# Cross-attention with layer norms, then a top-2 mixture-of-experts feed-forward block

A Trainium2 kernel in raw Bass, and a series of changes to it. Each change is traced through the code, then its result is given.

The kernel works on 2048 tokens of width 256 in 8 chunks of 256, with one hand-written instruction stream per engine and semaphores as the only ordering between streams. In the attention phase the vector engine takes statistics of a chunk of `x_sb`, GPSIMD turns them into `rstd1` and `nmr1`, the scalar engine normalises into `h_sb`, and the tensor engine transposes, projects, scores and weighs; the next chunk is prepared while the current one is attended. Each stream prepares chunk 0 in a preamble, runs the middle chunks in a `Fori` loop and the last after it, and it waits for counts that grow by a fixed step per chunk. Single buffers such as `st1`, `mv1`, `rstd1` and the PSUM bank `b_t` are reused every chunk, so each rewrite needs a wait, direct or through another engine, that covers the previous reader. A second phase runs the gated experts chunk by chunk and stores `y_sb`.

## The inputs

The reference program's inputs, by name, type and shape:

~~~text
x: float32 [32, 64, 256]
ctx_2048: float32 [32, 64, 256]
mask_BxS2_ik0: int32 [32, 64]
L0_xattn_Wq: float32 [256, 256]
L0_xattn_bq: float32 [256]
L0_xattn_Wk: float32 [256, 256]
L0_xattn_bk: float32 [256]
L0_xattn_Wv: float32 [256, 256]
L0_xattn_bv: float32 [256]
L0_xattn_Wo: float32 [256, 256]
L0_xattn_bo: float32 [256]
L0_xattn_ln_gamma: float32 [256]
L0_xattn_ln_beta: float32 [256]
L0_xattn_residual_scale: float32 []
L0_ffn_gate_w: float32 [8, 256]
L0_ffn_wd: float32 [8, 64, 256]
L0_ffn_bd: float32 [8, 64]
L0_ffn_wu: float32 [8, 256, 64]
L0_ffn_bu: float32 [8, 256]
L0_ffn_ws_d: float32 [64, 256]
L0_ffn_bs_d: float32 [64]
L0_ffn_ws_u: float32 [256, 64]
L0_ffn_bs_u: float32 [256]
~~~

## The kernel

This version passes the check below.

~~~python
import numpy as np
import concourse.bass as bass
from concourse import mybir
from contextlib import ExitStack
B, S, H = 32, 64, 256
NH, HD = 16, 16
NE, BOT = 8, 64
TOK = B * S
P = 128
KT = H // P
CH = 256
NCH = TOK // CH
TPC = CH // P
BPC = CH // S
PAIRS = NH // 2
PPH = PAIRS // KT
PM = NE * BOT // P
SG = BOT + NE
LN_EPS = 1e-5
SUM_EPS = 1e-8
SCORE_SCALE = 1.0 / float(np.sqrt(HD))
E_HI = float(np.exp(50.0))
E_LO = float(np.exp(-50.0))
RES_MAX = 0.3
C_BQ, C_BK, C_BV, C_BD, C_BS, C_N = 0, KT, 2 * KT, 3 * KT, 3 * KT + PM, 3 * KT + PM + 1
def xattn_moe(nc, x, ctx_t, mask_t, wq, wk, wv, wo, bo, gamma, beta, rscale, vecs,
              wdn, wsg, wup, wsu, bu, bsu, ident_d, sel_d, out):
    f32 = mybir.dt.float32
    ALU = mybir.AluOpType
    ACT = mybir.ActivationFunctionType
    es = ExitStack()
    with es:
        def sb(name, shape, dt=f32):
            return es.enter_context(nc.sbuf_tensor(name, shape, dt))
        def sem(name):
            return es.enter_context(nc.semaphore(name))
        wq_sb, wk_sb, wo_sb = sb("wq_sb", [P, KT, H]), sb("wk_sb", [P, KT, H]), sb("wo_sb", [P, KT, H])
        wv_sb = sb("wv_sb", [P, KT, 2, P])
        bo_sb, gamma_sb, beta_sb = sb("bo_sb", [P, H]), sb("gamma_sb", [P, H]), sb("beta_sb", [P, H])
        vec_sb = sb("vec_sb", [P, C_N])
        wdn_sb = sb("wdn_sb", [P, KT, NE * BOT])
        wsg_sb = sb("wsg_sb", [P, KT, SG])
        wup_sb = sb("wup_sb", [P, PM, H])
        w5_sb = sb("w5_sb", [SG + 1, H])
        ident = sb("ident", [P, P])
        wobv_sb = sb("wobv_sb", [P, H])
        sel_sb = sb("sel_sb", [SG, PM, P])
        ones_bd = sb("ones_bd", [P, 32])
        neg_half, base_e = sb("neg_half", [P, TPC]), sb("base_e", [P, TPC])
        iota = sb("iota", [P, NE])
        mask_i = sb("mask_i", [P, B], mybir.dt.int32)
        mask_f = sb("mask_f", [P, B])
        e_cap = sb("e_cap", [P, B])
        rs_in, rs, rs2 = sb("rs_in", [P, 1]), sb("rs", [P, 1]), sb("rs2", [P, 1])
        x_sb = sb("x_sb", [P, NCH * TPC * H])
        y_sb = sb("y_sb", [P, NCH * TPC * H])
        ctx_sb = sb("ctx_sb", [P, KT, CH])
        st1, mv1 = sb("st1", [P, TPC, 6]), sb("mv1", [P, TPC, 2])
        ve1, rstd1 = sb("ve1", [P, TPC]), sb("rstd1", [P, TPC])
        nm1, nmr1 = sb("nm1", [P, TPC]), sb("nmr1", [P, TPC])
        h_sb = sb("h_sb", [P, TPC, H])
        ht_sb = sb("ht_sb", [P, KT, CH])
        qt_sb, kt_sb = sb("qt_sb", [P, KT, CH]), sb("kt_sb", [P, KT, CH])
        qbd = sb("qbd", [P, 2, KT, 2, PPH, CH])
        vbd = sb("vbd", [P, BPC, PAIRS, 2, HD])
        e_sb = sb("e_sb", [P, 2, PAIRS * S])
        p_sb = sb("p_sb", [P, BPC, KT, PPH, S])
        rden = sb("rden", [P, KT * CH])
        ctxn = sb("ctxn", [P, KT, CH])
        u_sb = sb("u_sb", [P, TPC, H])
        sto, mvo = sb("sto", [P, TPC, 6]), sb("mvo", [P, TPC, 2])
        veo, pwo = sb("veo", [P, TPC]), sb("pwo", [P, TPC])
        mean_o, coef_d = sb("mean_o", [P, NCH * TPC]), sb("coef_d", [P, NCH * TPC])
        st2, mv2 = sb("st2", [P, TPC, 6]), sb("mv2", [P, TPC, 2])
        ve2, nm2 = sb("ve2", [P, TPC]), sb("nm2", [P, TPC])
        rstd2, nmr2 = sb("rstd2", [P, NCH * TPC]), sb("nmr2", [P, NCH * TPC])
        h2_sb = sb("h2_sb", [P, TPC, H])
        h2t_sb = sb("h2t_sb", [P, KT, CH])
        g_sb, gc_sb = sb("g_sb", [P, PM, CH]), sb("gc_sb", [P, PM, CH])
        hs_sb = sb("hs_sb", [P, CH])
        lg_sb = sb("lg_sb", [SG, CH])
        lt_sb, m8 = sb("lt_sb", [P, TPC, NE]), sb("m8", [P, TPC, NE])
        i8 = sb("i8", [P, TPC, NE], mybir.dt.uint32)
        eq0, eq1 = sb("eq0", [P, TPC, NE]), sb("eq1", [P, TPC, NE])
        w0, w1 = sb("w0", [P, TPC, NE]), sb("w1", [P, TPC, NE])
        comb = sb("comb", [P, TPC, NE])
        dl, e2 = sb("dl", [P, TPC]), sb("e2", [P, TPC])
        s12, r1, r2 = sb("s12", [P, TPC]), sb("r1", [P, TPC]), sb("r2", [P, TPC])
        banks = [es.enter_context(nc.psum_tensor(f"bank{n}", [P, 512], f32)) for n in range(8)]
        b_t, b_q, b_k, b_s, b_pv, b_den, b_o = (banks[0], banks[1], banks[2], banks[3:5], banks[5],
                                                banks[6], banks[7])
        b_t2, b_sg, b_gt, b_d, b_bc, b_u = banks[0], banks[1], banks[2], banks[3:5], banks[5:7], banks[7]
        x0_in, x1_in, xr_in = sem("x0_in"), sem("x1_in"), sem("xr_in")
        ident_in, wq_in, wk_in, wv_in, vec_in = (sem("ident_in"), sem("wq_in"), sem("wk_in"),
                                                 sem("wv_in"), sem("vec_in"))
        mask_in, attn_w_in, ffn_w_in, iota_in = (sem("mask_in"), sem("attn_w_in"), sem("ffn_w_in"),
                                                 sem("iota_in"))
        ctx_in, qbd_in, stored = sem("ctx_in"), sem("qbd_in"), sem("stored")
        zeros_set, pool_const, ones_set, hs_ones, cap_set, rs_set = (
            sem("zeros_set"), sem("pool_const"), sem("ones_set"), sem("hs_ones"), sem("cap_set"),
            sem("rs_set"))
        stats1_raw, stats1, p_ve1, p_pw1, coef1 = (sem("stats1_raw"), sem("stats1"), sem("p_ve1"),
                                                   sem("p_pw1"), sem("coef1"))
        p_nm1, p_nm2, mvo_free = sem("p_nm1"), sem("p_nm2"), sem("mvo_free")
        bias_psum, bias_ready = sem("bias_psum"), sem("bias_ready")
        h_ready, t_psum, ht_ready = sem("h_ready"), sem("t_psum"), sem("ht_ready")
        q_psum, k_psum, v_psum = sem("q_psum"), sem("k_psum"), sem("v_psum")
        qt_ready, kt_ready, vbd_ready = sem("qt_ready"), sem("kt_ready"), sem("vbd_ready")
        s_psum, e_ready, p_ready = sem("s_psum"), sem("e_ready"), sem("p_ready")
        den_psum, rden_ready, ctxn_ready, o_psum = (sem("den_psum"), sem("rden_ready"),
                                                    sem("ctxn_ready"), sem("o_psum"))
        t_ready, statso_raw, statso = sem("t_ready"), sem("statso_raw"), sem("statso")
        p_veo, p_pwo, xb_ready, coef_o = sem("p_veo"), sem("p_pwo"), sem("xb_ready"), sem("coef_o")
        u_ready, y_ready, stats2_raw, stats2 = (sem("u_ready"), sem("y_ready"), sem("stats2_raw"),
                                                sem("stats2"))
        p_ve2, p_pw2, coef2 = sem("p_ve2"), sem("p_pw2"), sem("coef2")
        h2_ready, t2_psum, h2t_ready = sem("h2_ready"), sem("t2_psum"), sem("h2t_ready")
        sg_psum, lg_ready, lt_psum, lt_ready = (sem("sg_psum"), sem("lg_ready"), sem("lt_psum"),
                                                sem("lt_ready"))
        m8_ready, i8_ready, dl_ready, e2_ready, eq_ready = (sem("m8_ready"), sem("i8_ready"),
                                                            sem("dl_ready"), sem("e2_ready"),
                                                            sem("eq_ready"))
        s12_ready, r1_ready, r2_ready, w_ready, comb_ready = (sem("s12_ready"), sem("r1_ready"),
                                                              sem("r2_ready"), sem("w_ready"),
                                                              sem("comb_ready"))
        ct_psum, ct_ready, hs_ready = sem("ct_psum"), sem("ct_ready"), sem("hs_ready")
        d_psum, bc_psum, g_ready, gc_ready = sem("d_psum"), sem("bc_psum"), sem("g_ready"), sem("gc_ready")
        u_psum, out_ready = sem("u_psum"), sem("out_ready")
        def tile(buf, c, t):
            return buf[:, bass.ds((c * TPC + t) * H, H)]
        def chunk(buf, c):
            return buf[:, bass.ds(c * TPC * H, TPC * H)]
        def held(engine, value):
            return value if isinstance(value, int) else engine.snap(engine.to_reg(value))
        def wait_alone(engine, signal, value, passed):
            engine.wait_ge(passed, 1)
            engine.wait_ge(signal, value)
        block = es.enter_context(nc.Block())
        @block.sync
        def _(sp):
            def load_ctx(c):
                src = ctx_t[0] if isinstance(c, int) and c == 0 else ctx_t[bass.ds(c, 1)]
                if not (isinstance(c, int) and c == 0):
                    src = src.rearrange("a p k t -> (a p) k t")
                nc.sync.dma_start(ctx_sb[:, :, :], src).then_inc(ctx_in, 16)
            def spread_q(c, slot):
                sp.wait_ge(qt_ready, c + 1)
                for par in range(2):
                    for j in range(PPH):
                        r = HD * (2 * j + par)
                        nc.sync.dma_start(qbd[r:r + HD, slot, :, par, j, :],
                                          qt_sb[r:r + HD, :, :]).then_inc(qbd_in, 16)
            xv = x.rearrange("(n p) d -> p n d", p=P)
            xs = x_sb[:, :].rearrange("p (n d) -> p n d", d=H)
            nc.sync.dma_start(xs[:, 0:TPC], xv[:, 0:TPC]).then_inc(x0_in, 16)
            nc.sync.dma_start(ident[:, :], ident_d[:, 0:P]).then_inc(ident_in, 16)
            nc.sync.dma_start(wq_sb[:, :, :], wq).then_inc(wq_in, 16)
            load_ctx(0)
            nc.sync.dma_start(xs[:, TPC:2 * TPC], xv[:, TPC:2 * TPC]).then_inc(x1_in, 16)
            sp.wait_ge(zeros_set, 1)
            spread_q(0, 0)
            nc.sync.dma_start(xs[:, 2 * TPC:], xv[:, 2 * TPC:]).then_inc(xr_in, 16)
            nc.sync.dma_start(iota[:, :], ident_d[:, P:P + NE]).then_inc(iota_in, 16)
            for dst, src in ((wdn_sb[:, :, :], wdn), (wsg_sb[:, :, :], wsg), (wup_sb[:, :, :], wup),
                             (w5_sb[0:BOT, :], wsu), (w5_sb[BOT:SG, :], bu), (w5_sb[SG:SG + 1, :], bsu),
                             (sel_sb[BOT:SG, :, :], sel_d)):
                nc.sync.dma_start(dst, src).then_inc(ffn_w_in, 16)
            def prepare(c, slot):
                sp.wait_ge(v_psum, c)
                load_ctx(c)
                spread_q(c, slot)
            sp.wait_ge(zeros_set, 2)
            with nc.sync.Fori(1, NCH - 1, 2) as i:
                prepare(i, 1)
                prepare(i + 1, 0)
            prepare(NCH - 1, 1)
            with nc.sync.Fori(0, NCH) as j:
                sp.wait_ge(out_ready, j + 1)
                nc.sync.dma_start(out[bass.ds(j * CH, CH), :].rearrange("(t p) d -> p t d", p=P),
                                  chunk(y_sb, j).rearrange("p (t d) -> p t d", d=H)).then_inc(stored, 16)
            sp.wait_ge(stored, 16 * NCH)
        @block.tensor
        def _(pe):
            def matmul(o, w, m, first=True, last=True):
                return nc.tensor.matmul(o, w, m, start=first, stop=last)
            def transpose_h(c):
                pe.wait_ge(h_ready, c + 1)
                for k in range(KT):
                    for t in range(TPC):
                        o = k * CH + t * P
                        done = nc.tensor.transpose(b_t[:, o:o + P], h_sb[:, t, k * P:(k + 1) * P],
                                                   ident[:, :])
                done.then_inc(t_psum, 1)
            def project(dst, w, m_sb, done_sem):
                for m in range(KT):
                    for k in range(KT):
                        done = matmul(dst[:, m * CH:(m + 1) * CH], w[:, k, m * P:(m + 1) * P],
                                      m_sb[:, k, :], k == 0, k == KT - 1)
                done.then_inc(done_sem, 1)
            def values(c):
                for b in range(BPC):
                    for k in range(KT):
                        for par in range(2):
                            done = matmul(b_t[S * par:S * par + S, b * P:(b + 1) * P],
                                          ctx_sb[:, k, b * S:(b + 1) * S], wv_sb[:, k, par, :],
                                          k == 0, k == KT - 1)
                done.then_inc(v_psum, 1)
            def scores(b, slot):
                for hf in range(KT):
                    for par in range(2):
                        done = matmul(b_s[b % 2][S * par:S * par + S, hf * 256:(hf + 1) * 256],
                                      kt_sb[:, hf, b * S:(b + 1) * S],
                                      qbd[:, slot, hf, par, :, b * S:(b + 1) * S])
                done.then_inc(s_psum, 1)
            def weigh(c, b):
                pe.wait_ge(p_ready, BPC * c + b + 1)
                for hf in range(KT):
                    for j in range(PPH):
                        matmul(b_pv[32 * j:32 * j + 32, (hf * BPC + b) * S:(hf * BPC + b + 1) * S],
                               vbd[:, b, hf * PPH + j, :, :], p_sb[:, b, hf, j, :])
            def denominators(c):
                for j in range(PPH):
                    for hf in range(KT):
                        done = matmul(b_den[32 * j:32 * j + 32, hf * CH:(hf + 1) * CH], ones_bd[:, :],
                                      p_sb[:, :, hf, j, :])
                done.then_inc(den_psum, 1)
            def project_out(c):
                pe.wait_ge(ctxn_ready, c + 1)
                for t in range(TPC):
                    for k in range(KT):
                        done = matmul(b_o[:, t * H:(t + 1) * H], ctxn[:, k, t * P:(t + 1) * P],
                                      wo_sb[:, k, :], k == 0, k == KT - 1)
                done.then_inc(o_psum, 1)
            def queries(c):
                pe.wait_ge(ht_ready, c + 1)
                project(b_q, wq_sb, ht_sb, q_psum)
            def keys_values(c):
                pe.wait_ge(ctx_in, 16 * (c + 1))
                project(b_k, wk_sb, ctx_sb, k_psum)
                values(c)
            def attend(c, slot, prev, nxt):
                pe.wait_ge(qbd_in, 16 * 2 * PPH * (c + 1))
                pe.wait_ge(kt_ready, c + 1)
                scores(0, slot)
                scores(1, slot)
                if nxt:
                    transpose_h(c + 1)
                if prev:
                    project_out(c - 1)
                if nxt:
                    queries(c + 1)
                pe.wait_ge(vbd_ready, c + 1)
                weigh(c, 0)
                scores(2, slot)
                weigh(c, 1)
                scores(3, slot)
                weigh(c, 2)
                weigh(c, 3)
                denominators(c)
                if nxt:
                    keys_values(c + 1)
            def bias_through_wo():
                for k in range(KT):
                    done = matmul(b_o[:, 0:H], vec_sb[:, C_BV + k:C_BV + k + 1].broadcast_to([P, P]),
                                  wo_sb[:, k, :], k == 0, k == KT - 1)
                done.then_inc(bias_psum, 1)
            def transpose_h2(c):
                pe.wait_ge(h2_ready, c + 1)
                for k in range(KT):
                    for t in range(TPC):
                        o = k * CH + t * P
                        done = nc.tensor.transpose(b_t2[:, o:o + P], h2_sb[:, t, k * P:(k + 1) * P],
                                                   ident[:, :])
                done.then_inc(t2_psum, 1)
            def shared_and_gates(c):
                pe.wait_ge(h2t_ready, c + 1)
                for k in range(KT):
                    done = matmul(b_sg[0:SG, 0:CH], wsg_sb[:, k, :], h2t_sb[:, k, :], k == 0, k == KT - 1)
                done.then_inc(sg_psum, 1)
            def logits_to_tokens(c):
                wait_alone(pe, lg_ready, c + 1, t_psum)
                for t in range(TPC):
                    done = nc.tensor.transpose(b_gt[:, CH + t * NE:CH + (t + 1) * NE],
                                               lg_sb[BOT:SG, t * P:(t + 1) * P], ident[BOT:SG, BOT:SG])
                done.then_inc(lt_psum, 1)
            def combine_to_rows(c):
                pe.wait_ge(comb_ready, c + 1)
                for t in range(TPC):
                    done = nc.tensor.transpose(b_gt[0:NE, t * P:(t + 1) * P], comb[:, t, :], ident[:, :])
                done.then_inc(ct_psum, 1)
            def down(c, half):
                for q in range(2):
                    m = 2 * half + q
                    for k in range(KT):
                        done = matmul(b_d[half][:, q * CH:(q + 1) * CH], wdn_sb[:, k, m * P:(m + 1) * P],
                                      h2t_sb[:, k, :], k == 0, k == KT - 1)
                done.then_inc(d_psum, 1)
            def broadcast_combine(c):
                pe.wait_ge(ct_ready, c + 1)
                for half in range(2):
                    for q in range(2):
                        done = matmul(b_bc[half][:, q * CH:(q + 1) * CH], sel_sb[BOT:SG, 2 * half + q, :],
                                      hs_sb[BOT:SG, :])
                    done.then_inc(bc_psum, 1)
            def up(c, t):
                tok = slice(t * P, (t + 1) * P)
                matmul(b_u[:, t * H:(t + 1) * H], hs_sb[0:SG + 1, tok], w5_sb[:, :], True, False)
                for m in range(PM):
                    if t == 0 and m % 2 == 0:
                        pe.wait_ge(gc_ready, 2 * c + m // 2 + 1)
                    done = matmul(b_u[:, t * H:(t + 1) * H], gc_sb[:, m, tok], wup_sb[:, m, :],
                                  False, m == PM - 1)
                return done
            def mix(c, prev, nxt):
                down(c, 0)
                combine_to_rows(c)
                if nxt:
                    transpose_h2(c + 1)
                down(c, 1)
                broadcast_combine(c)
                pe.wait_ge(hs_ready, c + 1)
                if nxt:
                    shared_and_gates(c + 1)
                if prev:
                    pe.wait_ge(out_ready, c)
                up(c, 0)
                if nxt:
                    logits_to_tokens(c + 1)
                up(c, 1).then_inc(u_psum, 1)
            pe.wait_ge(ident_in, 16)
            transpose_h(0)
            pe.wait_ge(wq_in, 16)
            queries(0)
            pe.wait_ge(wk_in, 16)
            pe.wait_ge(wv_in, 16)
            keys_values(0)
            pe.wait_ge(ones_set, 2)
            attend(0, 0, False, True)
            pe.wait_ge(vec_in, 16)
            pe.wait_ge(attn_w_in, 16 * 4)
            bias_through_wo()
            pe.wait_ge(bias_ready, 1)
            with nc.tensor.Fori(1, NCH - 1, 2) as i:
                attend(i, 1, True, True)
                attend(i + 1, 0, True, True)
            attend(NCH - 1, 1, True, False)
            pe.wait_ge(ffn_w_in, 16 * 7)
            transpose_h2(0)
            shared_and_gates(0)
            logits_to_tokens(0)
            project_out(NCH - 1)
            pe.wait_ge(t_ready, NCH)
            mix(0, False, True)
            with nc.tensor.Fori(1, NCH - 1) as j:
                mix(j, True, True)
            mix(NCH - 1, True, False)
        @block.scalar
        def _(act):
            def normalise(c):
                act.wait_ge(coef1, c + 1)
                for t in range(TPC):
                    done = nc.scalar.activation(h_sb[:, t, :], tile(x_sb, c, t), ACT.Identity,
                                                bias=nmr1[:, t:t + 1], scale=rstd1[:, t:t + 1])
                done.then_inc(h_ready, 1)
            def take_ht(c):
                act.wait_ge(t_psum, c + 1)
                nc.scalar.activation(ht_sb[:, :, :].rearrange("p k t -> p (k t)"), b_t[:, :],
                                     ACT.Copy).then_inc(ht_ready, 1)
            def take_q(c):
                act.wait_ge(q_psum, c + 1)
                for m in range(KT):
                    done = nc.scalar.activation(qt_sb[:, m, :], b_q[:, m * CH:(m + 1) * CH], ACT.Identity,
                                                bias=vec_sb[:, C_BQ + m:C_BQ + m + 1])
                done.then_inc(qt_ready, 1)
            def take_kv(c):
                act.wait_ge(k_psum, c + 1)
                for m in range(KT):
                    done = nc.scalar.activation(kt_sb[:, m, :], b_k[:, m * CH:(m + 1) * CH], ACT.Identity,
                                                bias=vec_sb[:, C_BK + m:C_BK + m + 1])
                done.then_inc(kt_ready, 1)
                act.wait_ge(v_psum, c + 1)
                for par in range(2):
                    r = slice(S * par, S * par + S)
                    done = nc.scalar.activation(vbd[r, :, :, par, :].rearrange("p b q d -> p (b q) d"),
                                                b_t[r, :].rearrange("p (b d) -> p b d", d=HD), ACT.Copy)
                done.then_inc(vbd_ready, 1)
            def exp(c, b):
                act.wait_ge(s_psum, BPC * c + b + 1)
                nc.scalar.activation(e_sb[:, b % 2, :], b_s[b % 2][:, :], ACT.Exp,
                                     scale=SCORE_SCALE).then_inc(e_ready, 1)
            def attend(c, nxt):
                exp(c, 0)
                if nxt:
                    normalise(c + 1)
                exp(c, 1)
                if nxt:
                    take_ht(c + 1)
                    take_q(c + 1)
                exp(c, 2)
                exp(c, 3)
                if nxt:
                    take_kv(c + 1)
            def normalise2(c):
                act.wait_ge(coef2, c + 1)
                for t in range(TPC):
                    done = nc.scalar.activation(h2_sb[:, t, :], tile(y_sb, c, t), ACT.Identity,
                                                bias=nmr2[:, bass.ds(c * TPC + t, 1)],
                                                scale=rstd2[:, bass.ds(c * TPC + t, 1)])
                done.then_inc(h2_ready, 1)
            def take_h2t(c):
                act.wait_ge(t2_psum, c + 1)
                nc.scalar.activation(h2t_sb[:, :, :].rearrange("p k t -> p (k t)"), b_t2[:, :],
                                     ACT.Copy).then_inc(h2t_ready, 1)
            def gelu_shared(c):
                act.wait_ge(sg_psum, c + 1)
                nc.scalar.activation(hs_sb[0:BOT, :], b_sg[0:BOT, 0:CH], ACT.Gelu,
                                     bias=vec_sb[0:BOT, C_BS:C_BS + 1]).then_inc(hs_ready, 1)
            def gelu(c, half):
                act.wait_ge(d_psum, 2 * c + half + 1)
                for q in range(2):
                    m = 2 * half + q
                    done = nc.scalar.activation(g_sb[:, m, :], b_d[half][:, q * CH:(q + 1) * CH], ACT.Gelu,
                                                bias=vec_sb[:, C_BD + m:C_BD + m + 1])
                done.then_inc(g_ready, 1)
            def mix(c, nxt):
                if nxt:
                    normalise2(c + 1)
                gelu(c, 0)
                gelu(c, 1)
                if nxt:
                    take_h2t(c + 1)
                    act.wait_ge(u_psum, c + 1)
                    gelu_shared(c + 1)
            nc.scalar.dma_start(vec_sb[:, :], vecs).then_inc(vec_in, 16)
            nc.scalar.dma_start(wk_sb[:, :, :], wk).then_inc(wk_in, 16)
            nc.scalar.dma_start(wv_sb[:, :, :, :], wv).then_inc(wv_in, 16)
            nc.scalar.dma_start(mask_i[0:S, :], mask_t).then_inc(mask_in, 16)
            nc.scalar.dma_start(mask_i[S:P, :], mask_t).then_inc(mask_in, 16)
            nc.scalar.dma_start(rs_in[:, :], rscale.partition_broadcast(P)).then_inc(mask_in, 16)
            nc.scalar.dma_start(wo_sb[:, :, :], wo).then_inc(attn_w_in, 16)
            nc.scalar.dma_start(bo_sb[:, :], bo.partition_broadcast(P)).then_inc(attn_w_in, 16)
            nc.scalar.dma_start(gamma_sb[:, :], gamma.partition_broadcast(P)).then_inc(attn_w_in, 16)
            nc.scalar.dma_start(beta_sb[:, :], beta.partition_broadcast(P)).then_inc(attn_w_in, 16)
            normalise(0)
            take_ht(0)
            act.wait_ge(vec_in, 16)
            take_q(0)
            act.wait_ge(hs_ones, 1)
            take_kv(0)
            with nc.scalar.Fori(0, NCH - 1) as i:
                attend(i, True)
            attend(NCH - 1, False)
            normalise2(0)
            take_h2t(0)
            gelu_shared(0)
            with nc.scalar.Fori(0, NCH - 1) as j:
                mix(j, True)
            mix(NCH - 1, False)
        @block.vector
        def _(dve):
            V = nc.vector
            def stats_x(c, n, before):
                for t in range(TPC):
                    done = V.bn_stats(st1[:, t, :], tile(x_sb, c, t))
                done.then_inc(stats1_raw, 1)
                wait_alone(dve, stats1_raw, n, stats1_raw)
                if before is not None:
                    dve.wait_ge(p_nm1, before)
                for t in range(TPC):
                    done = V.bn_aggr(mv1[:, t, :], st1[:, t, :])
                done.then_inc(stats1, 1)
            def cap(c, b):
                dve.wait_ge(e_ready, BPC * c + b + 1)
                V.tensor_scalar(p_sb[:, b, :, :, :].rearrange("p h j s -> p (h j s)"), e_sb[:, b % 2, :],
                                e_cap[:, bass.ds(c * BPC + b, 1)], E_LO, ALU.min,
                                ALU.max).then_inc(p_ready, 1)
            def divide(c):
                dve.wait_ge(den_psum, c + 1)
                V.reciprocal(rden[:, :], b_den[:, :]).then_inc(rden_ready, 1)
                dve.wait_ge(rden_ready, c + 1)
                V.tensor_tensor(ctxn[:, :, :].rearrange("p k t -> p (k t)"), b_pv[:, :], rden[:, :],
                                ALU.mult).then_inc(ctxn_ready, 1)
            def delta_stats(c):
                dve.wait_ge(o_psum, c + 1)
                V.tensor_tensor(chunk(y_sb, c).rearrange("p (t d) -> p t d", d=H),
                                b_o[:, :].rearrange("p (t d) -> p t d", d=H),
                                wobv_sb[:, :].unsqueeze(1).broadcast_to([P, TPC, H]),
                                ALU.add).then_inc(t_ready, 1)
                wait_alone(dve, t_ready, c + 1, stats1_raw)
                for t in range(TPC):
                    done = V.bn_stats(sto[:, t, :], tile(y_sb, c, t))
                done.then_inc(statso_raw, 1)
                wait_alone(dve, statso_raw, c + 1, stats1_raw)
                dve.wait_ge(mvo_free, c + 1)
                for t in range(TPC):
                    done = V.bn_aggr(mvo[:, t, :], sto[:, t, :])
                done.then_inc(statso, 1)
            def add_delta(c, first=False):
                dve.wait_ge(coef_o, c + 1)
                for t in range(TPC):
                    n = bass.ds(c * TPC + t, 1)
                    done = V.scalar_tensor_tensor(u_sb[:, t, :], tile(y_sb, c, t), mean_o[:, n],
                                                  gamma_sb[:, :], ALU.subtract, ALU.mult)
                done.then_inc(u_ready, 1)
                dve.wait_ge(u_ready, c + 1)
                for t in range(TPC):
                    n = bass.ds(c * TPC + t, 1)
                    done = V.scalar_tensor_tensor(tile(y_sb, c, t), u_sb[:, t, :], coef_d[:, n],
                                                  tile(x_sb, c, t), ALU.mult, ALU.add)
                done.then_inc(y_ready, 1)
                wait_alone(dve, y_ready, held(dve, c + 1), stats1_raw)
                for t in range(TPC):
                    done = V.bn_stats(st2[:, t, :], tile(y_sb, c, t))
                done.then_inc(stats2_raw, 1)
                wait_alone(dve, stats2_raw, c + 1, stats1_raw)
                if not first:
                    dve.wait_ge(p_nm2, c)
                for t in range(TPC):
                    done = V.bn_aggr(mv2[:, t, :], st2[:, t, :])
                done.then_inc(stats2, 1)
            def attend(c, prev, nxt):
                if nxt:
                    stats_x(c + 1, held(dve, c + 2), held(dve, c + 1))
                cap(c, 0)
                cap(c, 1)
                if prev:
                    delta_stats(c - 1)
                cap(c, 2)
                cap(c, 3)
                divide(c)
            def take_logits(c):
                dve.wait_ge(sg_psum, c + 1)
                V.tensor_copy(lg_sb[BOT:SG, :], b_sg[BOT:SG, 0:CH]).then_inc(lg_ready, 1)
            def choose(c):
                dve.wait_ge(lt_psum, c + 1)
                V.tensor_copy(lt_sb[:, :, :].rearrange("p t e -> p (t e)"),
                              b_gt[:, CH:CH + TPC * NE]).then_inc(lt_ready, 1)
                wait_alone(dve, lt_ready, c + 1, stats1_raw)
                for t in range(TPC):
                    done = V.max(m8[:, t, :], lt_sb[:, t, :])
                done.then_inc(m8_ready, 1)
                dve.wait_ge(m8_ready, c + 1)
                V.tensor_tensor(dl[:, :].unsqueeze(2), m8[:, :, 1:2], m8[:, :, 0:1],
                                ALU.subtract).then_inc(dl_ready, 1)
                for t in range(TPC):
                    done = V.max_index(i8[:, t, :], m8[:, t, :], lt_sb[:, t, :])
                done.then_inc(i8_ready, 1)
                dve.wait_ge(i8_ready, c + 1)
                for n, eq in enumerate((eq0, eq1)):
                    done = V.tensor_tensor(eq[:, :, :], iota[:, :].unsqueeze(1).broadcast_to([P, TPC, NE]),
                                           i8[:, :, n:n + 1].broadcast_to([P, TPC, NE]), ALU.is_equal)
                done.then_inc(eq_ready, 1)
            def combine(c):
                dve.wait_ge(e2_ready, c + 1)
                V.tensor_scalar(s12[:, :], e2[:, :], 1.0, None, ALU.add).then_inc(s12_ready, 1)
                dve.wait_ge(s12_ready, c + 1)
                V.reciprocal(r1[:, :], s12[:, :]).then_inc(r1_ready, 1)
                dve.wait_ge(r1_ready, c + 1)
                V.tensor_tensor(r2[:, :], e2[:, :], r1[:, :], ALU.mult).then_inc(r2_ready, 1)
                dve.wait_ge(r2_ready, c + 1)
                dve.wait_ge(eq_ready, c + 1)
                V.tensor_tensor(w0[:, :, :], eq0[:, :, :], r1[:, :].unsqueeze(2).broadcast_to([P, TPC, NE]),
                                ALU.mult)
                V.tensor_tensor(w1[:, :, :], eq1[:, :, :], r2[:, :].unsqueeze(2).broadcast_to([P, TPC, NE]),
                                ALU.mult).then_inc(w_ready, 1)
                dve.wait_ge(w_ready, c + 1)
                V.tensor_tensor(comb[:, :, :], w0[:, :, :], w1[:, :, :], ALU.add).then_inc(comb_ready, 1)
            def mix(c, nxt, after):
                dve.wait_ge(ct_psum, c + 1)
                V.tensor_copy(hs_sb[BOT:SG, :], b_gt[0:NE, 0:CH]).then_inc(ct_ready, 1)
                for half in range(2):
                    dve.wait_ge(bc_psum, 2 * c + half + 1)
                    dve.wait_ge(g_ready, 2 * c + half + 1)
                    V.tensor_tensor(gc_sb[:, 2 * half:2 * half + 2, :].rearrange("p m t -> p (m t)"),
                                    g_sb[:, 2 * half:2 * half + 2, :].rearrange("p m t -> p (m t)"),
                                    b_bc[half][:, :], ALU.mult).then_inc(gc_ready, 1)
                if nxt:
                    take_logits(c + 1)
                    choose(c + 1)
                if after:
                    add_delta(c + 2)
                dve.wait_ge(u_psum, c + 1)
                V.tensor_tensor(chunk(y_sb, c), b_u[:, :], chunk(y_sb, c), ALU.add).then_inc(out_ready, 1)
                if nxt:
                    combine(c + 1)
            dve.wait_ge(x0_in, 16)
            stats_x(0, 1, None)
            V.memset(qbd[:, 0, :, :, :, :], 0.0).then_inc(zeros_set, 1)
            V.memset(qbd[:, 1, :, :, :, :], 0.0).then_inc(zeros_set, 1)
            V.memset(vbd[:, :, :, :, :], 0.0)
            V.memset(ones_bd[:, :], 0.0).then_inc(ones_set, 1)
            dve.wait_ge(ones_set, 1)
            for par in range(2):
                done = V.memset(ones_bd[S * par:S * par + S, HD * par:HD * par + HD], 1.0 + SUM_EPS)
            done.then_inc(ones_set, 1)
            V.memset(hs_sb[BOT:P, :], 1.0).then_inc(hs_ones, 1)
            dve.wait_ge(mask_in, 16 * 3)
            V.tensor_copy(mask_f[:, :], mask_i[:, :]).then_inc(cap_set, 1)
            V.tensor_scalar(rs[:, :], rs_in[:, :], 0.0, RES_MAX, ALU.max, ALU.min).then_inc(rs_set, 1)
            dve.wait_ge(cap_set, 1)
            V.tensor_scalar(mask_f[:, :], mask_f[:, :], 0.5, E_HI, ALU.is_gt, ALU.mult).then_inc(cap_set, 1)
            dve.wait_ge(rs_set, 1)
            V.tensor_tensor(rs2[:, :], rs[:, :], rs[:, :], ALU.mult).then_inc(rs_set, 1)
            dve.wait_ge(cap_set, 2)
            V.tensor_scalar(e_cap[:, :], mask_f[:, :], E_LO, None, ALU.max).then_inc(cap_set, 1)
            dve.wait_ge(x1_in, 16)
            dve.wait_ge(cap_set, 3)
            attend(0, False, True)
            dve.wait_ge(xr_in, 16)
            dve.wait_ge(attn_w_in, 16 * 4)
            dve.wait_ge(bias_psum, 1)
            V.tensor_tensor(wobv_sb[:, :], b_o[:, 0:H], bo_sb[:, :], ALU.add).then_inc(bias_ready, 1)
            dve.wait_ge(bias_ready, 1)
            with nc.vector.Fori(1, NCH - 1) as i:
                attend(i, True, True)
            add_delta(0, True)
            attend(NCH - 1, True, False)
            add_delta(1)
            take_logits(0)
            delta_stats(NCH - 1)
            dve.wait_ge(iota_in, 16)
            choose(0)
            combine(0)
            with nc.vector.Fori(0, NCH - 2) as j:
                mix(j, True, True)
            mix(NCH - 2, True, False)
            mix(NCH - 1, False, False)
        @block.gpsimd
        def _(pool):
            G = nc.gpsimd
            def coef_x(c, n, first=False):
                wait_alone(pool, stats1, n, pool_const)
                G.tensor_scalar(ve1[:, :].unsqueeze(2), mv1[:, :, 1:2], LN_EPS, 1.0, ALU.add,
                                ALU.mult).then_inc(p_ve1, 1)
                wait_alone(pool, p_ve1, n, pool_const)
                G.tensor_scalar(nm1[:, :].unsqueeze(2), mv1[:, :, 0:1], -1.0, 0.0, ALU.mult,
                                ALU.add).then_inc(p_nm1, 1)
                pool.wait_ge(p_nm1, c + 1)
                if not first:
                    pool.wait_ge(h_ready, c)
                G.tensor_tensor(rstd1[:, :], ve1[:, :], neg_half[:, :], ALU.pow).then_inc(p_pw1, 1)
                pool.wait_ge(p_pw1, c + 1)
                G.tensor_tensor(nmr1[:, :], nm1[:, :], rstd1[:, :], ALU.mult).then_inc(coef1, 1)
            def coef_delta(c):
                pool.wait_ge(h_ready, c + 1)
                G.tensor_tensor(chunk(x_sb, c).rearrange("p (t d) -> p t d", d=H),
                                chunk(x_sb, c).rearrange("p (t d) -> p t d", d=H),
                                beta_sb[:, :].unsqueeze(1).broadcast_to([P, TPC, H]),
                                ALU.add).then_inc(xb_ready, 1)
                wait_alone(pool, xb_ready, c + 1, pool_const)
                pool.wait_ge(statso, c + 1)
                G.tensor_scalar(veo[:, :].unsqueeze(2), mvo[:, :, 1:2], rs2[:, 0:1], LN_EPS, ALU.mult,
                                ALU.add).then_inc(p_veo, 1)
                pool.wait_ge(p_veo, c + 1)
                G.tensor_copy(mean_o[:, bass.ds(c * TPC, TPC)].unsqueeze(2), mvo[:, :, 0:1]).then_inc(mvo_free, 1)
                pool.wait_ge(mvo_free, c + 2)
                G.tensor_tensor(pwo[:, :], veo[:, :], neg_half[:, :], ALU.pow).then_inc(p_pwo, 1)
                pool.wait_ge(p_pwo, c + 1)
                G.tensor_tensor(coef_d[:, bass.ds(c * TPC, TPC)], pwo[:, :],
                                rs[:, 0:1].broadcast_to([P, TPC]), ALU.mult).then_inc(coef_o, 1)
                pool.wait_ge(coef_o, c + 1)
            def coef_y(c, n):
                G.tensor_scalar(ve2[:, :].unsqueeze(2), mv2[:, :, 1:2], LN_EPS, 1.0, ALU.add,
                                ALU.mult).then_inc(p_ve2, 1)
                wait_alone(pool, p_ve2, n, pool_const)
                G.tensor_scalar(nm2[:, :].unsqueeze(2), mv2[:, :, 0:1], -1.0, 0.0, ALU.mult,
                                ALU.add).then_inc(p_nm2, 1)
                pool.wait_ge(p_nm2, c + 1)
                G.tensor_tensor(rstd2[:, bass.ds(c * TPC, TPC)], ve2[:, :], neg_half[:, :],
                                ALU.pow).then_inc(p_pw2, 1)
                pool.wait_ge(p_pw2, c + 1)
                G.tensor_tensor(nmr2[:, bass.ds(c * TPC, TPC)], nm2[:, :], rstd2[:, bass.ds(c * TPC, TPC)],
                                ALU.mult).then_inc(coef2, 1)
                pool.wait_ge(coef2, c + 1)
            def attend(c, prev, nxt):
                if nxt:
                    coef_x(c + 1, held(pool, c + 2))
                    pool.wait_ge(coef1, c + 2)
                if prev:
                    coef_delta(c - 1)
            def exp_difference(c):
                pool.wait_ge(dl_ready, c + 1)
                G.tensor_tensor(e2[:, :], base_e[:, :], dl[:, :], ALU.pow).then_inc(e2_ready, 1)
            for n, (dst, value) in enumerate(((neg_half, -0.5), (base_e, float(np.e)))):
                G.memset(dst[:, :], value).then_inc(pool_const, 1)
                pool.wait_ge(pool_const, n + 1)
            G.memset(mean_o[:, :], 0.0).then_inc(mvo_free, 1)
            pool.wait_ge(mvo_free, 1)
            coef_x(0, 1, True)
            pool.wait_ge(coef1, 1)
            attend(0, False, True)
            pool.wait_ge(xr_in, 16)
            pool.wait_ge(attn_w_in, 16 * 4)
            pool.wait_ge(rs_set, 2)
            with nc.gpsimd.Fori(1, NCH - 1) as i:
                attend(i, True, True)
            pool.wait_ge(stats2, 1)
            coef_y(0, 1)
            attend(NCH - 1, True, False)
            pool.wait_ge(stats2, 2)
            coef_y(1, 2)
            coef_delta(NCH - 1)
            exp_difference(0)
            pool.wait_ge(e2_ready, 1)
            with nc.gpsimd.Fori(0, NCH - 2) as j:
                n, before = held(pool, j + 3), held(pool, j + 2)
                exp_difference(j + 1)
                wait_alone(pool, e2_ready, before, pool_const)
                pool.wait_ge(stats2, n)
                coef_y(j + 2, n)
            exp_difference(NCH - 1)
_ORDER = ["x", "ctx_t", "mask_t", "wq", "wk", "wv", "wo", "bo", "gamma", "beta", "rscale", "vecs",
          "wdn", "wsg", "wup", "wsu", "bu", "bsu", "ident_d", "sel_d"]
def _layout(i):
    def rows(w, n):
        return w.T.reshape(-1, P, n).transpose(1, 0, 2)
    a = {k: np.asarray(v) for k, v in i.items()}
    d = {}
    d["x"] = a["x"].reshape(TOK, H)
    d["ctx_t"] = a["ctx_2048"].reshape(NCH, CH, KT, P).transpose(0, 3, 2, 1)
    d["mask_t"] = a["mask_BxS2_ik0"].T
    for n in "qko":
        d["w" + n] = rows(a["L0_xattn_W" + n], H)
    wv = rows(a["L0_xattn_Wv"], H).reshape(P, KT, PAIRS, 2, HD)
    d["wv"] = wv.transpose(0, 1, 3, 2, 4).reshape(P, KT, 2, P)
    d["bo"], d["gamma"], d["beta"] = a["L0_xattn_bo"], a["L0_xattn_ln_gamma"], a["L0_xattn_ln_beta"]
    d["rscale"] = a["L0_xattn_residual_scale"].reshape(1)
    bs = a["L0_ffn_bs_d"]
    d["vecs"] = np.concatenate([a["L0_xattn_bq"].reshape(KT, P), a["L0_xattn_bk"].reshape(KT, P),
                                a["L0_xattn_bv"].reshape(KT, P),
                                a["L0_ffn_bd"].reshape(PM, P), np.concatenate([bs, bs])[None]]).T
    d["wdn"] = rows(a["L0_ffn_wd"].reshape(NE * BOT, H), NE * BOT)
    d["wsg"] = rows(np.concatenate([a["L0_ffn_ws_d"], a["L0_ffn_gate_w"]]), SG)
    d["wup"] = a["L0_ffn_wu"].transpose(0, 2, 1).reshape(PM, P, H).transpose(1, 0, 2)
    d["wsu"] = a["L0_ffn_ws_u"].T
    d["bu"] = a["L0_ffn_bu"]
    d["bsu"] = a["L0_ffn_bs_u"].reshape(1, H)
    d["ident_d"] = np.concatenate([np.eye(P, dtype=np.float32),
                                   np.tile(np.arange(NE, dtype=np.float32), (P, 1))], axis=1)
    sel = np.zeros((NE, PM, P), np.float32)
    for e in range(NE):
        sel[e, e // 2, BOT * (e % 2):BOT * (e % 2) + BOT] = 1.0
    d["sel_d"] = sel
    return {k: np.ascontiguousarray(v) for k, v in d.items()}
def kernel(**inputs):
    import concourse.bacc as bacc
    from concourse.bass_utils import run_bass_kernel_spmd
    nc = bacc.Bacc("TRN2", target_bir_lowering=False, num_devices=1)
    data = _layout(inputs)
    arrays, args = {}, []
    for name in _ORDER:
        arrays[f"in_{name}"] = data[name]
        args.append(nc.dram_tensor(f"in_{name}", data[name].shape, mybir.dt.from_np(data[name].dtype),
                                   kind="ExternalInput").ap())
    args.append(nc.dram_tensor("out_y", (TOK, H), mybir.dt.float32, kind="ExternalOutput").ap())
    xattn_moe(nc, *args)
    r = run_bass_kernel_spmd(nc, [arrays], core_ids=[0])
    return r.results[0]["out_y"].reshape(B, S, H)
~~~

## The check

Each version is built for the chip and then run in the instruction-level simulator with its race detector on. The run must end, and the outputs must be finite and agree with the reference within bounds. A version can fail by a data race (a PSUM bank conflict among them), a semaphore race, a deadlock, NaN or inf, wrong values, a read of memory that it has not written, or a refusal by the build. The simulator fills memory that was never written with NaN and refuses most reads of bytes that still belong to an earlier tile.

## Change 1, to the kernel above

~~~diff
--- before.py
+++ after.py
@@ -603,10 +603,9 @@
             V.tensor_tensor(rs2[:, :], rs[:, :], rs[:, :], ALU.mult).then_inc(rs_set, 1)
             dve.wait_ge(cap_set, 2)
             V.tensor_scalar(e_cap[:, :], mask_f[:, :], E_LO, None, ALU.max).then_inc(cap_set, 1)
-            dve.wait_ge(x1_in, 16)
             dve.wait_ge(cap_set, 3)
+            dve.wait_ge(xr_in, 16)
             attend(0, False, True)
-            dve.wait_ge(xr_in, 16)
             dve.wait_ge(attn_w_in, 16 * 4)
             dve.wait_ge(bias_psum, 1)
             V.tensor_tensor(wobv_sb[:, :], b_o[:, 0:H], bo_sb[:, :], ALU.add).then_inc(bias_ready, 1)
~~~

The change removes the vector engine's wait on `x1_in` and moves its wait on `xr_in` ahead of `attend(0, False, True)`. Two things are to be checked: whether the `xr_in` load, queued behind `spread_q(0, 0)`, can be issued without anything that `attend(0, False, True)` produces, and whether chunk 1 of `x_sb` is known to have landed when `stats_x` reads it.

On the sync queue the `xr_in` load follows `spread_q(0, 0)`, which needs `zeros_set` at 1 and `qt_ready` at 1. The first `qbd` memset raises `zeros_set` ahead of the moved wait. `qt_ready` comes from `take_q(0)`, behind `queries(0)`, `take_ht(0)`, `transpose_h(0)`, `normalise(0)` and `coef_x(0, 1, True)`, which needs nothing from another engine but `stats1` at 1 from `stats_x(0, 1, None)`. Nothing in this chain needs `attend(0, False, True)`, so the wait ends.

No line now waits on `x1_in`, so chunk 1 rests on `xr_in`. Both loads are issued by `nc.sync`, chunk 1 first, and both have 128 partitions as the slowest dimension on each side, so each runs on all 16 DMA engines. The Trainium skill's page "DMA: Bandwidth & Descriptors" states that an engine's semaphore increment lands only after every earlier write from that engine. `xr_in` at 16 takes one increment from each of the 16, so every share of chunk 1 has landed before `stats_x` reads it.

Verdict: it passes the check.

Result: the version passed the check.

## Change 2, to the kernel above

~~~diff
--- before.py
+++ after.py
@@ -234,31 +234,32 @@
             def queries(c):
                 pe.wait_ge(ht_ready, c + 1)
                 project(b_q, wq_sb, ht_sb, q_psum)
-            def keys_values(c):
+            def keys(c):
                 pe.wait_ge(ctx_in, 16 * (c + 1))
                 project(b_k, wk_sb, ctx_sb, k_psum)
-                values(c)
             def attend(c, slot, prev, nxt):
                 pe.wait_ge(qbd_in, 16 * 2 * PPH * (c + 1))
                 pe.wait_ge(kt_ready, c + 1)
                 scores(0, slot)
+                if nxt:
+                    transpose_h(c + 1)
                 scores(1, slot)
                 if nxt:
-                    transpose_h(c + 1)
+                    queries(c + 1)
                 if prev:
                     project_out(c - 1)
-                if nxt:
-                    queries(c + 1)
                 pe.wait_ge(vbd_ready, c + 1)
                 weigh(c, 0)
                 scores(2, slot)
                 weigh(c, 1)
                 scores(3, slot)
+                if nxt:
+                    keys(c + 1)
                 weigh(c, 2)
                 weigh(c, 3)
                 denominators(c)
                 if nxt:
-                    keys_values(c + 1)
+                    values(c + 1)
             def bias_through_wo():
                 for k in range(KT):
                     done = matmul(b_o[:, 0:H], vec_sb[:, C_BV + k:C_BV + k + 1].broadcast_to([P, P]),
@@ -332,8 +333,9 @@
             pe.wait_ge(wq_in, 16)
             queries(0)
             pe.wait_ge(wk_in, 16)
+            keys(0)
             pe.wait_ge(wv_in, 16)
-            keys_values(0)
+            values(0)
             pe.wait_ge(ones_set, 2)
             attend(0, 0, False, True)
             pe.wait_ge(vec_in, 16)
@@ -388,14 +390,15 @@
                 act.wait_ge(s_psum, BPC * c + b + 1)
                 nc.scalar.activation(e_sb[:, b % 2, :], b_s[b % 2][:, :], ACT.Exp,
                                      scale=SCORE_SCALE).then_inc(e_ready, 1)
-            def attend(c, nxt):
+            def attend(c, nxt, after):
                 exp(c, 0)
                 if nxt:
-                    normalise(c + 1)
+                    take_ht(c + 1)
                 exp(c, 1)
                 if nxt:
-                    take_ht(c + 1)
                     take_q(c + 1)
+                if after:
+                    normalise(c + 2)
                 exp(c, 2)
                 exp(c, 3)
                 if nxt:
@@ -443,13 +446,15 @@
             nc.scalar.dma_start(beta_sb[:, :], beta.partition_broadcast(P)).then_inc(attn_w_in, 16)
             normalise(0)
             take_ht(0)
+            normalise(1)
             act.wait_ge(vec_in, 16)
             take_q(0)
             act.wait_ge(hs_ones, 1)
             take_kv(0)
-            with nc.scalar.Fori(0, NCH - 1) as i:
-                attend(i, True)
-            attend(NCH - 1, False)
+            with nc.scalar.Fori(0, NCH - 2) as i:
+                attend(i, True, True)
+            attend(NCH - 2, True, False)
+            attend(NCH - 1, False, False)
             normalise2(0)
             take_h2t(0)
             gelu_shared(0)
@@ -518,11 +523,13 @@
                 for t in range(TPC):
                     done = V.bn_aggr(mv2[:, t, :], st2[:, t, :])
                 done.then_inc(stats2, 1)
-            def attend(c, prev, nxt):
-                if nxt:
-                    stats_x(c + 1, held(dve, c + 2), held(dve, c + 1))
+            def attend(c, prev, after):
+                if after:
+                    n, before = held(dve, c + 3), held(dve, c + 2)
                 cap(c, 0)
                 cap(c, 1)
+                if after:
+                    stats_x(c + 2, n, before)
                 if prev:
                     delta_stats(c - 1)
                 cap(c, 2)
@@ -586,6 +593,9 @@
             dve.wait_ge(x0_in, 16)
             stats_x(0, 1, None)
             V.memset(qbd[:, 0, :, :, :, :], 0.0).then_inc(zeros_set, 1)
+            dve.wait_ge(stats1, 1)
+            dve.wait_ge(x1_in, 16)
+            stats_x(1, 2, 1)
             V.memset(qbd[:, 1, :, :, :, :], 0.0).then_inc(zeros_set, 1)
             V.memset(vbd[:, :, :, :, :], 0.0)
             V.memset(ones_bd[:, :], 0.0).then_inc(ones_set, 1)
@@ -603,16 +613,16 @@
             V.tensor_tensor(rs2[:, :], rs[:, :], rs[:, :], ALU.mult).then_inc(rs_set, 1)
             dve.wait_ge(cap_set, 2)
             V.tensor_scalar(e_cap[:, :], mask_f[:, :], E_LO, None, ALU.max).then_inc(cap_set, 1)
-            dve.wait_ge(x1_in, 16)
             dve.wait_ge(cap_set, 3)
+            dve.wait_ge(xr_in, 16)
             attend(0, False, True)
-            dve.wait_ge(xr_in, 16)
             dve.wait_ge(attn_w_in, 16 * 4)
             dve.wait_ge(bias_psum, 1)
             V.tensor_tensor(wobv_sb[:, :], b_o[:, 0:H], bo_sb[:, :], ALU.add).then_inc(bias_ready, 1)
             dve.wait_ge(bias_ready, 1)
-            with nc.vector.Fori(1, NCH - 1) as i:
+            with nc.vector.Fori(1, NCH - 2) as i:
                 attend(i, True, True)
+            attend(NCH - 2, True, False)
             add_delta(0, True)
             attend(NCH - 1, True, False)
             add_delta(1)
@@ -672,10 +682,10 @@
                 G.tensor_tensor(nmr2[:, bass.ds(c * TPC, TPC)], nm2[:, :], rstd2[:, bass.ds(c * TPC, TPC)],
                                 ALU.mult).then_inc(coef2, 1)
                 pool.wait_ge(coef2, c + 1)
-            def attend(c, prev, nxt):
-                if nxt:
-                    coef_x(c + 1, held(pool, c + 2))
-                    pool.wait_ge(coef1, c + 2)
+            def attend(c, prev, after):
+                if after:
+                    coef_x(c + 2, held(pool, c + 3))
+                    pool.wait_ge(coef1, c + 3)
                 if prev:
                     coef_delta(c - 1)
             def exp_difference(c):
@@ -688,12 +698,15 @@
             pool.wait_ge(mvo_free, 1)
             coef_x(0, 1, True)
             pool.wait_ge(coef1, 1)
+            coef_x(1, 2)
+            pool.wait_ge(coef1, 2)
             attend(0, False, True)
             pool.wait_ge(xr_in, 16)
             pool.wait_ge(attn_w_in, 16 * 4)
             pool.wait_ge(rs_set, 2)
-            with nc.gpsimd.Fori(1, NCH - 1) as i:
+            with nc.gpsimd.Fori(1, NCH - 2) as i:
                 attend(i, True, True)
+            attend(NCH - 2, True, False)
             pool.wait_ge(stats2, 1)
             coef_y(0, 1)
             attend(NCH - 1, True, False)
~~~

The change moves `stats_x`, `coef_x` and `normalise` one chunk further ahead, splits `keys_values` into `keys` and `values`, and reorders the tensor engine's `attend`. Two things are to be checked: whether `mv1`, `rstd1` and `nmr1` are rewritten only after their readers finish, and whether `take_kv(c)` has finished reading `b_t` before `transpose_h(c + 1)` writes it.

`stats_x(c + 2, n, before)` waits for `p_nm1` at c + 2 before `bn_aggr` writes `mv1`. That count is raised by the second read of `mv1` for chunk c + 1, which is issued after the `p_ve1` wait covering the first. `coef_x(c + 2, ...)` waits for `h_ready` at c + 2, so `normalise(c + 1)` has read `rstd1` and `nmr1` before either is rewritten. The first place holds.

`b_t` is `banks[0]`. `take_kv(0)` raises `kt_ready`, and only then reads `b_t` and raises `vbd_ready`. The tensor engine's `attend(0, 0, False, True)` waits for `qbd_in` and `kt_ready`, runs `scores(0, slot)` and enters `transpose_h(1)`, which waits for `h_ready` at 2. `normalise(1)` raises that, and it now stands before `take_kv(0)` on the scalar engine. `pe.wait_ge(vbd_ready, c + 1)` comes only after the transpose.

So the transpose can write all of bank 0 while `take_kv(0)` reads it. The Trainium skill's page "PSUM — Partial Sum Buffer" makes this pair a bank collision, and values not yet copied are overwritten.

Verdict: it fails with a data race.

Result: the version failed with a data race.

~~~text
PsumBankConflict: PSUM bank conflict (core 0): PE WRITE(bank0) and the earlier Activation READ(bank0) both use PSUM bank 0, partitions 0-31, and nothing orders them: the earlier instruction is Activation instruction #20 and engine PE is only synchronized with Activation instructions through #19. Two engines may not access one 2048-byte PSUM bank within the same 32-partition quadrant at the same time, reads included and whether or not their bytes overlap (here partitions 0-63 on Activation and 0-127 on PE): the bank is one single-ported RAM per partition and the hardware does not arbitrate. On trn2 the NEFF runs to completion and NRT reports TRAINIUM_NC_ERROR_TYPE_PSUM_COLLISION (NRT_EXEC_COMPLETED_WITH_ERR, code 1004), a colliding read can return corrupted data and a colliding Activation or DVE write is mostly dropped; measured for every pairing of a PE write, an Activation read or write and a DVE read or write in one block, clean across quadrants and across banks. Order the two with a semaphore wait, or put them on different banks. (neuron-cc's scheduler fences such pairs, in a pass concourse does not run; Tile serializes the accesses to each PSUM bank.)
[cut]
~~~

## Change 3, to the kernel above

~~~diff
--- before.py
+++ after.py
@@ -234,31 +234,32 @@
             def queries(c):
                 pe.wait_ge(ht_ready, c + 1)
                 project(b_q, wq_sb, ht_sb, q_psum)
-            def keys_values(c):
+            def keys(c):
                 pe.wait_ge(ctx_in, 16 * (c + 1))
                 project(b_k, wk_sb, ctx_sb, k_psum)
-                values(c)
             def attend(c, slot, prev, nxt):
                 pe.wait_ge(qbd_in, 16 * 2 * PPH * (c + 1))
                 pe.wait_ge(kt_ready, c + 1)
                 scores(0, slot)
+                if nxt:
+                    transpose_h(c + 1)
                 scores(1, slot)
                 if nxt:
-                    transpose_h(c + 1)
+                    queries(c + 1)
                 if prev:
                     project_out(c - 1)
-                if nxt:
-                    queries(c + 1)
                 pe.wait_ge(vbd_ready, c + 1)
                 weigh(c, 0)
                 scores(2, slot)
                 weigh(c, 1)
                 scores(3, slot)
+                if nxt:
+                    keys(c + 1)
                 weigh(c, 2)
                 weigh(c, 3)
                 denominators(c)
                 if nxt:
-                    keys_values(c + 1)
+                    values(c + 1)
             def bias_through_wo():
                 for k in range(KT):
                     done = matmul(b_o[:, 0:H], vec_sb[:, C_BV + k:C_BV + k + 1].broadcast_to([P, P]),
@@ -332,8 +333,9 @@
             pe.wait_ge(wq_in, 16)
             queries(0)
             pe.wait_ge(wk_in, 16)
+            keys(0)
             pe.wait_ge(wv_in, 16)
-            keys_values(0)
+            values(0)
             pe.wait_ge(ones_set, 2)
             attend(0, 0, False, True)
             pe.wait_ge(vec_in, 16)
@@ -388,14 +390,15 @@
                 act.wait_ge(s_psum, BPC * c + b + 1)
                 nc.scalar.activation(e_sb[:, b % 2, :], b_s[b % 2][:, :], ACT.Exp,
                                      scale=SCORE_SCALE).then_inc(e_ready, 1)
-            def attend(c, nxt):
+            def attend(c, nxt, after):
                 exp(c, 0)
                 if nxt:
-                    normalise(c + 1)
+                    take_ht(c + 1)
                 exp(c, 1)
                 if nxt:
-                    take_ht(c + 1)
                     take_q(c + 1)
+                if after:
+                    normalise(c + 2)
                 exp(c, 2)
                 exp(c, 3)
                 if nxt:
@@ -443,13 +446,15 @@
             nc.scalar.dma_start(beta_sb[:, :], beta.partition_broadcast(P)).then_inc(attn_w_in, 16)
             normalise(0)
             take_ht(0)
+            normalise(1)
             act.wait_ge(vec_in, 16)
             take_q(0)
             act.wait_ge(hs_ones, 1)
             take_kv(0)
-            with nc.scalar.Fori(0, NCH - 1) as i:
-                attend(i, True)
-            attend(NCH - 1, False)
+            with nc.scalar.Fori(0, NCH - 2) as i:
+                attend(i, True, True)
+            attend(NCH - 2, True, False)
+            attend(NCH - 1, False, False)
             normalise2(0)
             take_h2t(0)
             gelu_shared(0)
@@ -518,11 +523,13 @@
                 for t in range(TPC):
                     done = V.bn_aggr(mv2[:, t, :], st2[:, t, :])
                 done.then_inc(stats2, 1)
-            def attend(c, prev, nxt):
-                if nxt:
-                    stats_x(c + 1, held(dve, c + 2), held(dve, c + 1))
+            def attend(c, prev, after):
+                if after:
+                    n, before = held(dve, c + 3), held(dve, c + 2)
                 cap(c, 0)
                 cap(c, 1)
+                if after:
+                    stats_x(c + 2, n, before)
                 if prev:
                     delta_stats(c - 1)
                 cap(c, 2)
@@ -586,6 +593,8 @@
             dve.wait_ge(x0_in, 16)
             stats_x(0, 1, None)
             V.memset(qbd[:, 0, :, :, :, :], 0.0).then_inc(zeros_set, 1)
+            dve.wait_ge(x1_in, 16)
+            stats_x(1, 2, 1)
             V.memset(qbd[:, 1, :, :, :, :], 0.0).then_inc(zeros_set, 1)
             V.memset(vbd[:, :, :, :, :], 0.0)
             V.memset(ones_bd[:, :], 0.0).then_inc(ones_set, 1)
@@ -603,16 +612,16 @@
             V.tensor_tensor(rs2[:, :], rs[:, :], rs[:, :], ALU.mult).then_inc(rs_set, 1)
             dve.wait_ge(cap_set, 2)
             V.tensor_scalar(e_cap[:, :], mask_f[:, :], E_LO, None, ALU.max).then_inc(cap_set, 1)
-            dve.wait_ge(x1_in, 16)
             dve.wait_ge(cap_set, 3)
+            dve.wait_ge(xr_in, 16)
             attend(0, False, True)
-            dve.wait_ge(xr_in, 16)
             dve.wait_ge(attn_w_in, 16 * 4)
             dve.wait_ge(bias_psum, 1)
             V.tensor_tensor(wobv_sb[:, :], b_o[:, 0:H], bo_sb[:, :], ALU.add).then_inc(bias_ready, 1)
             dve.wait_ge(bias_ready, 1)
-            with nc.vector.Fori(1, NCH - 1) as i:
+            with nc.vector.Fori(1, NCH - 2) as i:
                 attend(i, True, True)
+            attend(NCH - 2, True, False)
             add_delta(0, True)
             attend(NCH - 1, True, False)
             add_delta(1)
@@ -672,10 +681,10 @@
                 G.tensor_tensor(nmr2[:, bass.ds(c * TPC, TPC)], nm2[:, :], rstd2[:, bass.ds(c * TPC, TPC)],
                                 ALU.mult).then_inc(coef2, 1)
                 pool.wait_ge(coef2, c + 1)
-            def attend(c, prev, nxt):
-                if nxt:
-                    coef_x(c + 1, held(pool, c + 2))
-                    pool.wait_ge(coef1, c + 2)
+            def attend(c, prev, after):
+                if after:
+                    coef_x(c + 2, held(pool, c + 3))
+                    pool.wait_ge(coef1, c + 3)
                 if prev:
                     coef_delta(c - 1)
             def exp_difference(c):
@@ -688,12 +697,15 @@
             pool.wait_ge(mvo_free, 1)
             coef_x(0, 1, True)
             pool.wait_ge(coef1, 1)
+            coef_x(1, 2)
+            pool.wait_ge(coef1, 2)
             attend(0, False, True)
             pool.wait_ge(xr_in, 16)
             pool.wait_ge(attn_w_in, 16 * 4)
             pool.wait_ge(rs_set, 2)
-            with nc.gpsimd.Fori(1, NCH - 1) as i:
+            with nc.gpsimd.Fori(1, NCH - 2) as i:
                 attend(i, True, True)
+            attend(NCH - 2, True, False)
             pool.wait_ge(stats2, 1)
             coef_y(0, 1)
             attend(NCH - 1, True, False)
~~~

The change runs `stats_x`, `coef_x` and `normalise` one chunk further ahead, splits `keys_values`, reorders the tensor engine's `attend`, and calls `stats_x(1, 2, 1)` after the first `qbd` memset. Two things are to be checked: whether the first `bn_aggr` has finished reading `st1` before `stats_x(1, 2, 1)` writes it, and whether `take_kv(c)` has read `b_t` before `transpose_h(c + 1)` overwrites it.

`stats_x(0, 1, None)` issues two `bn_stats`, waits for `stats1_raw` at 1 and issues two `bn_aggr` that read `st1`; the second raises `stats1`. The first `qbd` memset, `dve.wait_ge(x1_in, 16)` and `stats_x(1, 2, 1)` follow, and that call's first `bn_stats` writes `st1[:, 0, :]`. `x1_in` counts a load that needs nothing from the vector engine, and up to there the engine waits on neither `stats1` nor `zeros_set`. No wait orders the write after the first `bn_aggr`'s read: a data race on `st1`. On a chip the strict-FIFO vector queue puts a 4096-element memset between the two, so here only the detector's rule is broken.

The second place is a real hazard. `transpose_h(1)` waits for `h_ready` at 2, and `normalise(1)` now stands before `take_kv(0)`, which reads `b_t`; `vbd_ready` is awaited only after the transpose, so bank 0 can be overwritten while it is read. It is met later, because `normalise(1)` needs `coef_x(1, 2)`, which needs the aggregate of `stats_x(1, 2, 1)`.

Verdict: it fails with a data race.

Result: the version failed with a data race.

~~~text
RaceCondition: Single-core race (core 0)
WRITE(st1) without proper synchronization with prior op READ(st1) which is DVE instruction #3, but this WRITE is only synchronized with DVE instructions through #2.
Prior Instruction I-944 : DVE BNStatsAggregate wait:S[stats1_raw]>=1 out=[dt.float32@mv1_set:[[4, 128], [1, 2]]] in=[dt.float32@st1_set:[[12, 128], [1, 6]]] 
Current Instruction I-948 : DVE BNStats wait:S[x1_in]>=16 out=[dt.float32@st1_set:[[12, 128], [1, 6]]] in=[dt.float32@x_sb_set+512:[[4096, 128], [1, 256]]] 
~~~
